# A change to a kernel

A Trainium2 kernel in Tile for eight cores. Each change is traced through the code before it is run; then its result is given, and at the end why.

## The inputs

From the reference program:

~~~python
kernel_name = 'mk_flamingo_gated_d1_seqx_r4_51d8a4'
~~~

The reference program's inputs, by name, type and shape, before any split over the cores:

~~~text
x: bfloat16 [16, 256, 256]
ctx_1024: bfloat16 [16, 256, 256]
g_xattn: bfloat16 [1]
g_ffn: bfloat16 [1]
L0_xattn_Wq: bfloat16 [256, 256]
L0_xattn_bq: bfloat16 [256]
L0_xattn_Wk: bfloat16 [256, 256]
L0_xattn_bk: bfloat16 [256]
L0_xattn_Wv: bfloat16 [256, 256]
L0_xattn_bv: bfloat16 [256]
L0_ffn_router_kernel_DE: bfloat16 [256, 8]
L0_ffn_kernel_gating_EDF: bfloat16 [8, 256, 512]
L0_ffn_kernel_up_EDF: bfloat16 [8, 256, 512]
L0_ffn_kernel_down_EFD: bfloat16 [8, 512, 256]
~~~

## The kernel

This version passes the check below.

~~~python
import concourse.bass as bass
import concourse.tile as tile
from concourse import mybir
from concourse.dve_ops import TENSOR_MUL_SAT
F32 = mybir.dt.float32
BF16 = mybir.dt.bfloat16
AF = mybir.ActivationFunctionType
OP = mybir.AluOpType
AX = mybir.AxisListType
PSUM = bass.MemoryType.PSUM
P = 128
D = 256
H = 16
HD = 16
E = 8
F = 512
C = 128
EPS = 1e-5
INF = float("inf")
def input_shard_spec():
    ax = ("core_a", "core_b", "hbm")
    return {"x": (ax, None, None), "ctx_1024": (ax, None, None)}
def kernel(tc, ins, outs):
    nc = tc.nc
    x, ctx = ins["x"], ins["ctx_1024"]
    out = outs[0]
    from contextlib import ExitStack
    I32 = mybir.dt.int32
    U32 = mybir.dt.uint32
    F16 = mybir.dt.float16
    ET = mybir.EngineType
    with ExitStack() as st:
        const = st.enter_context(tc.tile_pool(name="const", bufs=1))
        wpool = st.enter_context(tc.tile_pool(name="wpool", bufs=1))
        act = st.enter_context(tc.tile_pool(name="act", bufs=1))
        work = st.enter_context(tc.tile_pool(name="work", bufs=2))
        ps_m = st.enter_context(tc.tile_pool(name="ps_m", bufs=2, space=PSUM))
        ps_x = tc.tile_pool(name="ps_x", bufs=1, space=PSUM)
        ps_xp = ps_x.__enter__()
        def ctile(pool, shape, dt, name):
            return pool.tile(shape, dt, name=name, tag=name)
        def wtile(shape, dt, name, bufs=2):
            return work.tile(shape, dt, name=name, tag=name, bufs=bufs)
        def psum_m(shape, dt):
            return ps_m.tile(shape, dt, name="pm", tag="m")
        xbank = [ps_xp.tile([P, 512], F32, name=f"xb{i}", tag=f"xb{i}") for i in range(6)]
        xt = ctile(act, [P, 2, 2, D], BF16, "xt")
        ct = ctile(act, [P, 2, 2, D], BF16, "ct")
        bqrow = ctile(const, [1, D], BF16, "bqrow")
        bkrow = ctile(const, [1, D], BF16, "bkrow")
        gt = ctile(const, [P, 2], BF16, "gt")
        bvb = ctile(const, [P, D], BF16, "bvb")
        wr = ctile(const, [P, 2, E], BF16, "wr")
        w_in = {n: ctile(wpool, [P, 2, D], BF16, "raw" + n) for n in ("Wk", "Wq", "Wv")}
        wqT = ctile(wpool, [P, 2, D], BF16, "wqT")
        wkT = ctile(wpool, [P, 2, D], BF16, "wkT")
        wvT = ctile(wpool, [P, 2, D], BF16, "wvT")
        ident = ctile(const, [P, P], BF16, "ident")
        mhalf = ctile(const, [P, 2], F32, "mhalf")
        va = ctile(act, [P, 2, 2, H, HD + 1], BF16, "va")
        tg = ctile(const, [P, 2], F32, "tg")
        dume = ctile(const, [P, 1], F32, "dume")
        warm = ctile(const, [P, 512], BF16, "warm")
        bqk = ctile(const, [P, 4], F32, "bqk")
        hmask = ctile(const, [P, 8], F32, "hmask")
        mb0 = ctile(const, [P, 1], F32, "mb0")
        qraw = ctile(act, [P, 2, 2, 2 * P], BF16, "qraw")
        cT = ctile(act, [P, 2, 4, P], BF16, "cT")
        xnT = ctile(act, [P, 2, 4, P], BF16, "xnT")
        qT = ctile(act, [P, 2, 8, 2, 2 * P], BF16, "qT")
        kT = ctile(act, [P, 2, 2, 2 * P], BF16, "kT")
        x1 = ctile(act, [P, 2, 2, D], F32, "x1")
        mine = ctile(act, [P, 2, 2, D], BF16, "mine")
        xb = ctile(act, [P, 2, 2, D], F32, "xb")
        tbv = ctile(const, [P, D], F32, "tbv")
        identf = ctile(const, [P, P], F32, "identf")
        onesf = ctile(const, [P, P], F32, "onesf")
        tri = ctile(const, [P, P], BF16, "tri")
        ones = ctile(const, [P, P], BF16, "ones")
        iotac = ctile(const, [P, C, E], BF16, "iotac")
        iota8 = ctile(const, [P, E], F32, "iota8")
        wrc = ctile(const, [P, 2, E], F32, "wrc")
        wrf = ctile(const, [P, 2, E], F32, "wrf")
        den = ctile(act, [P, 2, 2, 2, 8], F32, "den")
        okm = ctile(act, [P, 1], BF16, "okm")
        nraw = ctile(act, [1, 2, E], F32, "nraw")
        code = ctile(act, [1, 2], I32, "code")
        codef = ctile(act, [1, 16], F32, "codef")
        codes = ctile(act, [1, 8, 16], F32, "codes")
        gcode = ctile(act, [1, 1], I32, "gcode")
        hTs = [ctile(act, [P, 4, C], BF16, f"hT{i}") for i in range(4)]
        V, A, T, G = nc.vector, nc.scalar, nc.tensor, nc.gpsimd
        MS = tc.manual_schedule(engines={ET.PE, ET.Activation, ET.DVE, ET.Pool, ET.SP})
        MS.__enter__()
        def ldw(eng, n):
            eng.dma_start(out=w_in[n][:], in_=ins["L0_xattn_" + n].rearrange("(k p) d -> p k d", p=P))
        def ldx(b):
            nc.sync.dma_start(out=xt[:, b], in_=x[b].rearrange("(p j) d -> p j d", j=2))
        def ldc(b):
            nc.sync.dma_start(out=ct[:, b], in_=ctx[b].rearrange("(p j) d -> p j d", j=2))
        V.memset(warm[:], 1.0)
        for h_ in hTs:
            V.memset(h_[:], 0.0)
        V.memset(dume[:], 0.0)
        ldx(0)
        ldw(A, "Wk")
        ldc(0)
        ldw(A, "Wq")
        G.memset(ident[:], 0.0)
        G.affine_select(out=ident[:], in_=ident[:], compare_op=OP.not_equal, fill=1.0, base=0,
                        pattern=[[-1, P]], channel_multiplier=1)
        G.memset(mhalf[:], -0.5)
        G.memset(hmask[:], 1.0)
        G.affine_select(out=hmask[:], in_=hmask[:], compare_op=OP.is_ge, fill=0.0, base=0,
                        pattern=[[-HD, 8]], channel_multiplier=1)
        G.affine_select(out=hmask[:], in_=hmask[:], compare_op=OP.is_ge, fill=0.0, base=HD - 1,
                        pattern=[[HD, 8]], channel_multiplier=-1)
        G.memset(va[:, :, :, :, HD:HD + 1], 1.0)
        G.tensor_copy(out=identf[:], in_=ident[:])
        G.memset(onesf[:], 1.0 / D)
        nc.sync.dma_start(out=bkrow[:], in_=ins["L0_xattn_bk"].rearrange("(o f) -> o f", o=1))
        nc.sync.dma_start(out=bqrow[:], in_=ins["L0_xattn_bq"].rearrange("(o f) -> o f", o=1))
        A.activation(dume[:], dume[:], AF.Exp)
        ldw(nc.sync, "Wv")
        nc.sync.dma_start(out=gt[:, 0:1], in_=ins["g_xattn"][:].partition_broadcast(P))
        ldx(1)
        nc.sync.dma_start(out=bvb[:], in_=ins["L0_xattn_bv"][:].partition_broadcast(P))
        ldc(1)
        nc.sync.dma_start(out=wr[:], in_=ins["L0_ffn_router_kernel_DE"].rearrange("(k p) e -> p k e", p=P))
        nc.sync.dma_start(out=gt[:, 1:2], in_=ins["g_ffn"][:].partition_broadcast(P))
        wg, wu, wd = [], [], []
        for e in range(E):
            g_ = ctile(wpool, [P, 2, F], BF16, f"wg{e}")
            u_ = ctile(wpool, [P, 2, F], BF16, f"wu{e}")
            d_ = ctile(wpool, [P, 4, D], BF16, f"wd{e}")
            nc.sync.dma_start(out=g_[:], in_=ins["L0_ffn_kernel_gating_EDF"][e].rearrange("(k p) f -> p k f", p=P))
            nc.sync.dma_start(out=u_[:], in_=ins["L0_ffn_kernel_up_EDF"][e].rearrange("(k p) f -> p k f", p=P))
            nc.sync.dma_start(out=d_[:], in_=ins["L0_ffn_kernel_down_EFD"][e].rearrange("(k p) d -> p k d", p=P))
            wg.append(g_)
            wu.append(u_)
            wd.append(d_)
        def vcopy(out, in_):
            V.tensor_copy(out=out, in_=in_)
        def acopy(out, in_):
            A.copy(out=out, in_=in_)
        def ln_stats(srcs, tagp):
            n = len(srcs)
            mv = wtile([P, n, 2], F32, "mv" + tagp)
            bs = wtile([P, n, 6], F32, "bs" + tagp)
            for i, s in enumerate(srcs):
                V.bn_stats(out=bs[:, i], in_=s)
            for i, s in enumerate(srcs):
                V.bn_aggr(out=mv[:, i, :], in_=bs[:, i])
            ve = wtile([P, n], F32, "ve" + tagp)
            V.tensor_scalar(out=ve[:], in0=mv[:, :, 1], scalar1=EPS, scalar2=None, op0=OP.add)
            rs = wtile([P, n], F32, "rs" + tagp)
            G.tensor_tensor(out=rs[:], in0=ve[:], in1=mhalf[:, 0:n], op=OP.pow)
            return mv, rs
        def ln_apply(dst, srcs, mv, rs, eng=None):
            for j, s in enumerate(srcs):
                (eng or V).tensor_scalar(out=dst[:, j], in0=s, scalar1=mv[:, j, 0:1], scalar2=rs[:, j:j + 1],
                                op0=OP.subtract, op1=OP.mult)
        def w_transposes(n, dst, ev):
            pt = psum_m([P, 2, D], BF16)
            for dk in range(2):
                for ek in range(2):
                    T.transpose(out=pt[:, dk, ek * P:(ek + 1) * P], in_=w_in[n][:, ek, dk * P:(dk + 1) * P],
                                identity=ident[:])
            ev(out=dst[:], in_=pt[:])
        def xpose(src, b, dst, ev):
            pt = psum_m([P, 2, 2, P], BF16)
            for j in range(2):
                for dk in range(2):
                    T.transpose(out=pt[:, dk, j], in_=src[:, j, dk * P:(dk + 1) * P], identity=ident[:])
            ev(out=dst[:, :, 2 * b:2 * b + 2], in_=pt[:])
        def wq_of(dk, g):
            return wqT[:, dk, g * P:(g + 1) * P]
        def wk_of(dk, g):
            return wkT[:, dk, g * P:(g + 1) * P]
        def proj(b, dst, w_of, src, alloc, g0, ng, engs):
            pp = alloc([P, ng, 2 * P], F32)
            for gg in range(ng):
                for dk in range(2):
                    T.matmul(pp[:, gg], lhsT=w_of(dk, g0 + gg), rhs=src[:, dk, 2 * b:2 * b + 2].rearrange("p j t -> p (j t)"),
                             start=(dk == 0), stop=(dk == 1))
            raw = qraw if dst is qT else kT
            for gg in range(len(engs)):
                g = g0 + gg
                c = g if dst is qT else 2 + g
                bias = bqk[:, c:c + 1]
                if engs[gg] == "v":
                    V.tensor_scalar(out=raw[:, b, g], in0=pp[:, gg], scalar1=bias, scalar2=None, op0=OP.add)
                else:
                    A.activation(raw[:, b, g], pp[:, gg], AF.Identity, bias=bias)
            return pp
        def qmask(b, vs, g=None, eng=None):
            for v in vs:
                gs = slice(0, 2) if g is None else g
                (eng or V).tensor_scalar(out=qT[:, b, v, gs], in0=qraw[:, b, gs], scalar1=hmask[:, v:v + 1],
                                         scalar2=None, op0=OP.mult)
        def vproj(b):
            pv = psum_m([P, 2, D], F32)
            for j in range(2):
                for dk in range(2):
                    T.matmul(pv[:, j], lhsT=cT[:, dk, 2 * b + j], rhs=wvT[:, dk], start=(dk == 0), stop=(dk == 1))
            o, i_ = va[:, b, :, :, 0:HD], pv[:].rearrange("p j (h i) -> p j h i", h=H)
            V.tensor_scalar(out=o, in0=i_, scalar1=tg[:, 0:1], scalar2=None, op0=OP.mult)
        for i in range(5):
            T.matmul(xbank[4][:], lhsT=warm[:, 0:P], rhs=warm[:], start=True, stop=True)
        def xtile(i, bf):
            t = xbank[i]
            return lambda shape, dt: t[:].rearrange("p (g t) -> p g t", g=2)[:, 0:shape[1]]
        mv0, rs0 = ln_stats([xt[:, 0, j] for j in range(2)], "1")
        G.memset(tri[:], 1.0)
        G.affine_select(out=tri[:], in_=tri[:], compare_op=OP.is_gt, fill=0.0, base=0,
                        pattern=[[1, P]], channel_multiplier=-1)
        G.affine_select(out=tri[:], in_=tri[:], compare_op=OP.not_equal, fill=512.0, base=0,
                        pattern=[[-1, P]], channel_multiplier=1)
        G.memset(ones[:], 1.0)
        G.iota(iotac[:], pattern=[[1, C], [0, E]], base=0, channel_multiplier=0, allow_small_or_imprecise_dtypes=True)
        G.iota(iota8[:], pattern=[[1, E]], base=0, channel_multiplier=0, allow_small_or_imprecise_dtypes=True)
        w_transposes("Wk", wkT, vcopy)
        xpose(ct[:, 0], 0, cT, acopy)
        w_transposes("Wq", wqT, acopy)
        pb = psum_m([P, 4, 2], BF16)
        for g in range(4):
            T.transpose(out=pb[:, g, 0:1], in_=(bqrow, bkrow)[g // 2][:, (g % 2) * P:(g % 2 + 1) * P],
                        identity=ident[0:1, 0:1])
        xn0 = wtile([P, 2, D], BF16, "xn")
        ln_apply(xn0, [xt[:, 0, j] for j in range(2)], mv0, rs0)
        vcopy(out=bqk[:], in_=pb[:, :, 0])
        V.tensor_tensor(out=mb0[:], in0=bqk[:, 0:1], in1=hmask[:, 0:1], op=OP.mult)
        proj(0, kT, wk_of, cT, xtile(2, 0), 0, 2, "aa")
        xpose(xn0, 0, xnT, vcopy)
        w_transposes("Wv", wvT, acopy)
        pq = proj(0, qT, wq_of, xnT, xtile(0, 0), 0, 1, "")
        pr_ = proj(0, qT, wq_of, xnT, xtile(3, 0), 0, 1, "")
        A.activation(qT[:, 0, 0, 0], pq[:, 0], AF.Identity, scale=hmask[:, 0:1], bias=mb0[:, 0:1])
        V.tensor_scalar(out=qT[:, 0, 1, 0], in0=pr_[:, 0], scalar1=bqk[:, 0:1], scalar2=hmask[:, 1:2],
                        op0=OP.add, op1=OP.mult)
        A.activation(qraw[:, 0, 0], pq[:, 0], AF.Identity, bias=bqk[:, 0:1])
        proj(0, qT, wq_of, xnT, xtile(1, 0), 1, 1, "v")
        qmask(0, range(2, 4), 0)
        A.activation(tg[:, 0:1], gt[:, 0:1], AF.Tanh)
        ps_x.__exit__(None, None, None)
        ps_o = st.enter_context(tc.tile_pool(name="ps_o", bufs=1, space=PSUM, reuse_waits="tile"))
        ps_s = tc.tile_pool(name="ps_s", bufs=2, space=PSUM, reuse_waits="tile")
        ps_sp = ps_s.__enter__()
        def psum_s(shape, dt=F32):
            return ps_sp.tile(shape, dt, name="sc", tag="sc")
        def psum_o(i):
            return ps_o.tile([P, 512], F32, name=f"po{i}", tag=f"po{i}")
        mv1 = {}
        po = {}
        def scores(b, hp):
            G_, v2 = divmod(hp, 4)
            sc = psum_s([P, 2, 2, 2 * P])
            for i in range(2):
                for kt in range(2):
                    T.matmul(sc[:, i, kt], lhsT=kT[:, b, G_, kt * P:(kt + 1) * P], rhs=qT[:, b, 2 * v2 + i, G_],
                             start=True, stop=True)
            pr = wtile([P, 2, 2, 2 * P], BF16, "pr", 6)
            A.activation(pr[:], sc[:], AF.Exp, scale=0.25)
            return pr
        def po_view(b, G_):
            if (b, G_) not in po:
                po[b, G_] = psum_o(G_)
            return po[b, G_][:, 0:2 * 8 * (HD + 1)].rearrange("p (j h i) -> p j h i", j=2, h=8)
        def av(b, hp, pr):
            G_, v2 = divmod(hp, 4)
            pov = po_view(b, G_)
            for i in range(2):
                h = 8 * G_ + 2 * v2 + i
                for j in range(2):
                    for kt in range(2):
                        T.matmul(pov[:, j, h % 8], lhsT=pr[:, i, kt, j * P:(j + 1) * P], rhs=va[:, b, kt, h],
                                 start=(kt == 0), stop=(kt == 1))
        def attn_out(b, G_):
            pov = po_view(b, G_)
            rl = wtile([P, 2, 8], F32, "rl")
            V.reciprocal(out=rl[:], in_=pov[:, :, :, HD])
            at = wtile([P, 2, 8, HD], F32, "at")
            V.tensor_tensor(out=at[:], in0=pov[:, :, :, 0:HD],
                            in1=rl[:].unsqueeze(3).to_broadcast([P, 2, 8, HD]), op=OP.mult)
            d0 = 8 * HD * G_
            V.tensor_tensor(out=x1[:, b, :, d0:d0 + 8 * HD], in0=at[:].rearrange("p j h i -> p j (h i)"),
                            in1=xb[:, b, :, d0:d0 + 8 * HD], op=OP.add)
            V.tensor_copy(out=den[:, b, G_], in_=pov[:, :, :, HD])
        def range_check():
            cl = wtile([P, 4 * H], F32, "cl")
            dv = den[:].rearrange("p b g j h -> p (b g j h)")
            V.tensor_scalar(out=cl[:], in0=dv, scalar1=1e-25, scalar2=1e25, op0=OP.max, op1=OP.min)
            V.tensor_tensor(out=cl[:], in0=cl[:], in1=dv, op=OP.is_equal)
            V.tensor_reduce(out=okm[:], in_=cl[:], axis=AX.X, op=OP.min)
        def flags():
            pk = psum_m([P, 1], F32)
            T.matmul(pk[:], lhsT=ones[:], rhs=okm[:], start=True, stop=True)
            f2 = wtile([1, 1], F32, "f2")
            nm = wtile([1, 2], F32, "nm")
            V.tensor_scalar(out=f2[:], in0=pk[0:1, :], scalar1=P - 0.5, scalar2=2.0, op0=OP.is_lt, op1=OP.mult)
            V.tensor_reduce(out=nm[:], in_=nraw[:], axis=AX.X, op=OP.max)
            V.tensor_scalar(out=code[:], in0=nm[:], scalar1=C + 0.5, scalar2=f2[:, 0:1], op0=OP.is_gt, op1=OP.add)
            V.tensor_reduce(out=codef[:], in_=code[:].unsqueeze(1).to_broadcast([1, 16, 2]), axis=AX.X, op=OP.max)
        def share_flags():
            cc.remote_dma_broadcast_einops(codes[:], codef[:], remote_sem=cc.sems[3], repeat="R p f -> S p R f")
        def any_flag():
            cc.wait_inc(cc.sems[3], 16, acquire=[codes[:]])
            V.tensor_reduce(out=gcode[:], in_=codes[:].rearrange("p r f -> p (r f)"), axis=AX.X, op=OP.max)
        def route_steps(b, big):
            R = {"b": b}
            def s0():
                ptf = psum_m([P, 2, 2, P], F32)
                for j in range(2):
                    for dk in range(2):
                        T.transpose(out=ptf[:, dk, j], in_=x1[:, b, j, dk * P:(dk + 1) * P], identity=identf[:])
                x1T = wtile([P, 2, 2, P], F32, "x1T")
                big(out=x1T[:], in_=ptf[:])
                R["x1T"] = x1T
            def s0b():
                R["mv"], R["rs"] = ln_stats([x1[:, b, j] for j in range(2)], "2")
            def logits(j):
                if j == 0:
                    R["pl"] = psum_m([P, 2, E], F32)
                for dk in range(2):
                    T.matmul(R["pl"][:, j], lhsT=R["x1T"][:, dk, j], rhs=wrc[:, dk], start=(dk == 0), stop=(dk == 1))
            def s1a():
                logits(0)
            def s1():
                logits(1)
                pl = R["pl"]
                lg = wtile([P, 2, E], F32, "lg")
                vcopy(out=lg[:], in_=pl[:])
                mx = wtile([P, 2, 8], F32, "mx")
                ix = wtile([P, 2, 8], U32, "ix")
                for j in range(2):
                    V.max(out=mx[:, j], in_=lg[:, j])
                for j in range(2):
                    V.max_index(out=ix[:, j], in_max=mx[:, j], in_values=lg[:, j])
                ixf = wtile([P, 2, 2], F32, "ixf")
                vcopy(out=ixf[:], in_=ix[:, :, 0:2])
                E12 = wtile([P, 2, 2, E], F32, "E12")
                V.tensor_tensor(out=E12[:].rearrange("p j k e -> p (j k) e"),
                                in0=iota8[:].unsqueeze(1).to_broadcast([P, 4, E]),
                                in1=ixf[:].rearrange("p j k -> p (j k)").unsqueeze(2).to_broadcast([P, 4, E]),
                                op=OP.is_equal)
                m2 = wtile([P, 2, E], BF16, "m2")
                V.tensor_tensor(out=m2[:], in0=E12[:, :, 0], in1=E12[:, :, 1], op=OP.add)
                zz = wtile([P, 2, 8], F32, "zz")
                G.tensor_tensor(out=zz[:], in0=mx[:], in1=mx[:, :, 0:1].to_broadcast([P, 2, 8]), op=OP.subtract)
                G.tensor_tensor(out=zz[:], in0=zz[:], in1=R["rs"][:].unsqueeze(2).to_broadcast([P, 2, 8]), op=OP.mult)
                hi = wtile([P, 2, D], BF16, "hi", 4)
                ln_apply(hi, [x1[:, b, j] for j in range(2)], R["mv"], R["rs"], G)
                R.update(m2=m2, E12=E12, hi=hi, zz=zz)
            def s2():
                m2 = R["m2"]
                pp = psum_m([P, 3, E], F32)
                T.matmul(pp[:, 0], lhsT=tri[:], rhs=m2[:, 0], start=True, stop=True)
                T.matmul(pp[:, 1], lhsT=ones[:], rhs=m2[:, 0], start=True, stop=False)
                T.matmul(pp[:, 1], lhsT=tri[:], rhs=m2[:, 1], start=False, stop=True)
                for j in range(2):
                    T.matmul(pp[:, 2], lhsT=ones[:], rhs=m2[:, j], start=(j == 0), stop=(j == 1))
                pos = wtile([P, 2, E], BF16, "pos")
                V.tensor_scalar(out=pos[:], in0=pp[:, 0:2], scalar1=-512.0, scalar2=None, op0=OP.add)
                nn = wtile([1, E], I32, "nn")
                V.tensor_copy(out=nraw[:, b], in_=pp[0:1, 2])
                V.tensor_scalar(out=nn[:], in0=pp[0:1, 2], scalar1=1.0, scalar2=float(C), op0=OP.max, op1=OP.min)
                S = wtile([P, 2, C, E], BF16, "S")
                for j in range(2):
                    V.tensor_tensor(out=S[:, j], in0=iotac[:], in1=pos[:, j].unsqueeze(1).to_broadcast([P, C, E]),
                                    op=OP.is_equal)
                R.update(pos=pos, nn=nn, S=S)
            def s3():
                tz = wtile([P, 2, 8], F32, "tz")
                A.activation(tz[:], R["zz"][:], AF.Tanh, scale=0.5)
                R["tz"] = tz
            def s3b():
                tz = R["tz"]
                dn = wtile([P, 2, 8], F32, "dn")
                V.tensor_scalar(out=dn[:], in0=tz[:], scalar1=-1.0, scalar2=1.0, op0=OP.mult, op1=OP.add)
                V.reciprocal(out=dn[:], in_=dn[:])
                es = wtile([P, 2, 8], F32, "es")
                V.scalar_tensor_tensor(out=es[:], in0=tz[:], scalar=1.0, in1=dn[:], op0=OP.add, op1=OP.mult)
                p1 = wtile([P, 2], F32, "p1")
                V.tensor_reduce(out=p1[:], in_=es[:], axis=AX.X, op=OP.add)
                V.reciprocal(out=p1[:], in_=p1[:])
                dd = wtile([P, 2], F32, "dd")
                V.scalar_tensor_tensor(out=dd[:], in0=es[:, :, 1], scalar=-1.0, in1=p1[:], op0=OP.add, op1=OP.mult)
                R["dd"] = dd
            def s4():
                th = wtile([P, 2], F32, "th")
                A.activation(th[:], R["dd"][:], AF.Tanh, scale=-0.5)
                w12 = wtile([P, 2, 2], F32, "w12")
                G.tensor_scalar(out=w12[:, :, 0], in0=th[:], scalar1=0.5, scalar2=0.5, op0=OP.mult, op1=OP.add)
                G.tensor_scalar(out=w12[:, :, 1], in0=th[:], scalar1=-0.5, scalar2=0.5, op0=OP.mult, op1=OP.add)
                wa = wtile([P, 2, 2, E], F32, "wa")
                G.tensor_tensor(out=wa[:].rearrange("p j k e -> p (j k) e"),
                                in0=R["E12"][:].rearrange("p j k e -> p (j k) e"),
                                in1=w12[:].rearrange("p j k -> p (j k)").unsqueeze(2).to_broadcast([P, 4, E]),
                                op=OP.mult)
                wt = wtile([P, 2, E], BF16, "wt", 4)
                G.tensor_tensor(out=wt[:], in0=wa[:, :, 0], in1=wa[:, :, 1], op=OP.add)
                R["wt"] = wt
            return R, [s0, s1, s2, s3, s3b, s4, s0b, s1a]
        def gather(R, eg, evs):
            R["xg"] = wtile([P, 2, E, C], BF16, "xg")
            for m in range(2):
                pg = psum_m([P, 4, C], F32)
                for j in range(2):
                    T.matmul(pg[:], lhsT=R["hi"][:, j, m * P:(m + 1) * P],
                             rhs=R["S"][:, j, :, 4 * eg:4 * eg + 4].rearrange("p c e -> p e c"),
                             start=(j == 0), stop=(j == 1))
                evs[m](out=R["xg"][:, m, 4 * eg:4 * eg + 4], in_=pg[:])
        def gather_f():
            for m in range(2):
                for j in range(2):
                    T.matmul(fbank[1][m][:], lhsT=R0["hi"][:, j, m * P:(m + 1) * P],
                             rhs=R0["S"][:, j, :, 4:8].rearrange("p c e -> p e c"), start=(j == 0), stop=(j == 1))
        def evac_f(m):
            acopy(out=R0["xg"][:, m, 4:8], in_=fbank[1][m][:])
        gb = []
        def open_g():
            gb.append(psum_o(1))
            T.matmul(gb[0][:], lhsT=warm[:, 0:P], rhs=warm[:], start=True, stop=True)
        def gather_n(R, eg, m, ev):
            if "xg" not in R:
                R["xg"] = wtile([P, 2, E, C], BF16, "xg")
            pg = gb[0][:].rearrange("p (e c) -> p e c", e=4)
            for ei in range(4):
                e = 4 * eg + ei
                for j in range(2):
                    T.matmul(pg[:, ei].shape_from_register(R["sh"][e]), lhsT=R["hi"][:, j, m * P:(m + 1) * P],
                             rhs=R["S"][:, j, :, e].shape_from_register(R["sg"][e]),
                             start=(j == 0), stop=(j == 1))
            ev(out=R["xg"][:, m, 4 * eg:4 * eg + 4], in_=pg)
        def weigh(R, j):
            V.tensor_tensor(out=R["S"][:, j], in0=R["S"][:, j],
                            in1=R["wt"][:, j].unsqueeze(1).to_broadcast([P, C, E]), op=OP.mult)
        def scat_t(R, eg):
            if eg == 0:
                R["ST"] = wtile([P, E, 2, P], BF16, "ST")
            pt = psum_m([P, 4, 2, P], BF16)
            for ei in range(4):
                for j in range(2):
                    T.transpose(out=pt[:, ei, j], in_=R["S"][:, j, :, 4 * eg + ei], identity=ident[:])
            acopy(out=R["ST"][:, 4 * eg:4 * eg + 2], in_=pt[:, 0:2])
            vcopy(out=R["ST"][:, 4 * eg + 2:4 * eg + 4], in_=pt[:, 2:4])
        K = {}
        def shape_consts():
            for eng, vals in ((T, (1, E)), (A, (1, 4, C, C + 8)), (V, (1, 4, C, C + 8))):
                for v in vals:
                    K[eng, v] = eng.to_reg(v)
        def counts(R, eng, et):
            _, regs = nc.values_load_multi_w_load_instructions(
                R["nn"][0:1, 0:E], engines=[et], min_val=1, max_val=C,
                skip_runtime_bounds_check_because="clamped to [1, C] where it is computed")
            return regs
        def shapes(eng, first, regs, step, num, stride):
            k = lambda v: K[eng, v]
            sh = [eng.shape_register(first + e) for e in range(E)]
            for q in range(0, E, 4):
                eng.move_shape(sh[q:q + 4], [[(k(step), r), (k(stride), k(num)), (k(1), k(1)), (k(1), k(1))]
                                             for r in regs[q:q + 4]])
            return sh
        def counts_pe(R):
            regs = counts(R, T, ET.PE)
            R["sh"] = shapes(T, 8 * R["b"], regs, 1, 1, 1)
            R["sg"] = shapes(T, 16 + 8 * R["b"], regs, E, 1, 1)
        def counts_ew(R, eng, et):
            regs = counts(R, eng, et)
            for pad in range(2):
                R[eng, pad] = shapes(eng, 16 * pad + 8 * R["b"], regs, 1, 4, C + 8 * pad)
        def ffn_in(R, e):
            pgu = fbank[e % 2]
            for gu, w in ((0, wg), (1, wu)):
                for f in range(4):
                    for dk in range(2):
                        o, r = pgu[gu][:, f], R["xg"][:, dk, e]
                        o, r = o.shape_from_register(R["sh"][e]), r.shape_from_register(R["sh"][e])
                        T.matmul(o, lhsT=w[e][:, dk, f * P:(f + 1) * P], rhs=r, start=(dk == 0), stop=(dk == 1))
            sg = wtile([P, 4, C + 8], BF16, "sg", 3)[:, :, 0:C]
            rg = lambda eng, pad: R[eng, pad][e]
            A.activation(sg.shape_from_register(rg(A, 1)), pgu[0][:].shape_from_register(rg(A, 0)), AF.Silu)
            hT = hTs[e % 4]
            V.custom_op(TENSOR_MUL_SAT, out=hT[:].shape_from_register(rg(V, 0)),
                        in0=pgu[1][:].shape_from_register(rg(V, 0)), in1=sg.shape_from_register(rg(V, 1)),
                        s0=INF, s1=-INF)
            return hT
        def ffn_out(R, e, hT):
            if e == 0:
                R["ys"] = wtile([P, E, D], BF16, "ys")
            py = psum_m([P, D], F32)
            for f in range(4):
                T.matmul(py[:], lhsT=hT[:, f], rhs=wd[e][:, f], start=(f == 0), stop=(f == 3))
            A.copy(out=R["ys"][:, e], in_=py[:])
        def scatter(R, e):
            if e == 0:
                R["pf"] = psum_o(R["b"])
            for j in range(2):
                T.matmul(R["pf"][:, j * D:(j + 1) * D], lhsT=R["ST"][:, e, j], rhs=R["ys"][:, e],
                         start=(e == 0 and j == 0), stop=(e == E - 1), skip_group_check=True)
        def finish(b, R):
            for j in range(2):
                V.scalar_tensor_tensor(out=mine[:, b, j], in0=R["pf"][:, j * D:(j + 1) * D], scalar=tg[:, 1:2], in1=x1[:, b, j],
                                       op0=OP.mult, op1=OP.add)
        def stage_weights(e):
            g_, u_, d_ = wtile([P, 2, F], BF16, "sw_g", 1), wtile([P, 2, F], BF16, "sw_u", 1), wtile([P, 4, D], BF16, "sw_d", 1)
            one = bass.ds(e, 1)
            nc.sync.dma_start(out=g_[:], in_=ins["L0_ffn_kernel_gating_EDF"][one].rearrange("o (k p) f -> p (o k) f", p=P))
            nc.sync.dma_start(out=u_[:], in_=ins["L0_ffn_kernel_up_EDF"][one].rearrange("o (k p) f -> p (o k) f", p=P))
            nc.sync.dma_start(out=d_[:], in_=ins["L0_ffn_kernel_down_EFD"][one].rearrange("o (k p) d -> p (o k) d", p=P))
            return g_, u_, d_
        def swiglu(ws, xin, k):
            pgu = fbank[k]
            for gu in range(2):
                for f in range(4):
                    for dk in range(2):
                        T.matmul(pgu[gu][:, f], lhsT=ws[gu][:, dk, f * P:(f + 1) * P], rhs=xin[:, dk],
                                 start=(dk == 0), stop=(dk == 1))
            sg = wtile([P, 4, C], BF16, "sgr", 1)
            A.activation(sg[:], pgu[0][:], AF.Silu)
            hT = wtile([P, 4, C], BF16, "hTr", 1)
            V.tensor_tensor(out=hT[:], in0=pgu[1][:], in1=sg[:], op=OP.mult)
            py = psum_m([P, D], F32)
            for f in range(4):
                T.matmul(py[:], lhsT=hT[:, f], rhs=ws[2][:, f], start=(f == 0), stop=(f == 3))
            return py
        def overflow(b, R):
            mxn = wtile([1, 8], F32, "mxn")
            mxi = wtile([1, 8], U32, "mxi")
            V.max(out=mxn[:], in_=nraw[:, b])
            V.max_index(out=mxi[:], in_max=mxn[:], in_values=nraw[:, b])
            ni = wtile([1, 8], I32, "ni")
            V.tensor_copy(out=ni[:], in_=mxn[:])
            ei = wtile([1, 8], I32, "ei")
            V.tensor_copy(out=ei[:], in_=mxi[:])
            for k in range(3):
                n = nc.values_load(ni[0:1, k:k + 1], min_val=0, max_val=2 * P,
                                   skip_runtime_bounds_check_because="counts of 256 tokens")
                with tc.If(n > C):
                    e = nc.values_load(ei[0:1, k:k + 1], min_val=0, max_val=E - 1,
                                       skip_runtime_bounds_check_because="index of one of E values")
                    ws = stage_weights(e)
                    pc = wtile([P, 2], F32, "pc")
                    wc = wtile([P, 2], BF16, "wc")
                    V.tensor_scalar(out=pc[:], in0=R["pos"][:, :, bass.ds(e, 1)].rearrange("p j o -> p (j o)"),
                                    scalar1=-float(C), scalar2=None, op0=OP.add)
                    V.tensor_copy(out=wc[:], in_=R["wt"][:, :, bass.ds(e, 1)].rearrange("p j o -> p (j o)"))
                    S2 = wtile([P, 2, C], BF16, "S2")
                    ST2 = wtile([P, 2, P], BF16, "ST2")
                    xg2 = wtile([P, 2, C], BF16, "xg2")
                    for j in range(2):
                        V.tensor_scalar(out=S2[:, j], in0=iotac[:, :, 0], scalar1=pc[:, j:j + 1], scalar2=None,
                                        op0=OP.is_equal)
                    pg = psum_m([P, 2, C], F32)
                    for m in range(2):
                        for j in range(2):
                            T.matmul(pg[:, m], lhsT=R["hi"][:, j, m * P:(m + 1) * P], rhs=S2[:, j],
                                     start=(j == 0), stop=(j == 1))
                    acopy(out=xg2[:], in_=pg[:])
                    pw = psum_m([P, 1], F32)
                    for j in range(2):
                        T.matmul(pw[:], lhsT=S2[:, j], rhs=wc[:, j:j + 1], start=(j == 0), stop=(j == 1))
                    ws2 = wtile([P, 1], F32, "ws2")
                    vcopy(out=ws2[:], in_=pw[:])
                    pt = psum_m([P, 2, P], BF16)
                    for j in range(2):
                        T.transpose(out=pt[:, j], in_=S2[:, j], identity=ident[:])
                    vcopy(out=ST2[:], in_=pt[:])
                    py = swiglu(ws, xg2, 0)
                    ys2 = wtile([P, D], BF16, "ys2")
                    A.activation(ys2[:], py[:], AF.Copy, scale=ws2[:, 0:1])
                    pa = psum_m([P, 2, D], F32)
                    for j in range(2):
                        T.matmul(pa[:, j], lhsT=ST2[:, j], rhs=ys2[:], start=True, stop=True)
                    for j in range(2):
                        V.scalar_tensor_tensor(out=mine[:, b, j], in0=pa[:, j], scalar=tg[:, 1:2], in1=mine[:, b, j],
                                               op0=OP.mult, op1=OP.add)
        def safe_attention():
            qv, kv = qT[:].rearrange("p b v g t -> p (b v g) t"), kT[:].rearrange("p b g t -> p (b g) t")
            vv = va[:].rearrange("p b kt h i -> p kt b h i")
            with tc.For_i(0, 2, 1) as b:
                with tc.For_i(0, 8, 1) as v:
                    for G_ in range(2):
                        qc, kc = wtile([P, 2 * P], BF16, "qc"), wtile([P, 2 * P], BF16, "kc")
                        vcopy(out=qc[:], in_=qv[:, bass.ds(b * 16 + v * 2 + G_, 1)].rearrange("p o t -> p (o t)"))
                        vcopy(out=kc[:], in_=kv[:, bass.ds(b * 2 + G_, 1)].rearrange("p o t -> p (o t)"))
                        hd = v + 8 * G_
                        for j in range(2):
                            ps = psum_m([P, 2 * P], F32)
                            T.matmul(ps[:], lhsT=qc[:, j * P:(j + 1) * P], rhs=kc[:], start=True, stop=True)
                            nm = wtile([P, 1], F32, "rnm")
                            V.tensor_reduce(out=nm[:], in_=ps[:], axis=AX.X, op=OP.max)
                            V.tensor_scalar(out=nm[:], in0=nm[:], scalar1=-0.25, scalar2=None, op0=OP.mult)
                            ex = wtile([P, 2, P], BF16, "rex")
                            A.activation(ex[:], ps[:].rearrange("p (k t) -> p k t", k=2), AF.Exp, scale=0.25,
                                         bias=nm[:, 0:1])
                            pt = psum_m([P, 2, P], BF16)
                            for kt in range(2):
                                T.transpose(out=pt[:, kt], in_=ex[:, kt], identity=ident[:])
                            pT = wtile([P, 2, P], BF16, "rpT")
                            vcopy(out=pT[:], in_=pt[:])
                            pv = psum_m([P, HD + 1], F32)
                            for kt in range(2):
                                T.matmul(pv[:], lhsT=pT[:, kt],
                                         rhs=vv[:, kt, bass.ds(b, 1), bass.ds(hd, 1)].rearrange("p o q i -> p (o q i)"),
                                         start=(kt == 0), stop=(kt == 1))
                            rl = wtile([P, 1], F32, "rrl")
                            V.reciprocal(out=rl[:], in_=pv[:, HD:HD + 1])
                            xo = x1[:, bass.ds(b, 1), j, bass.ds(hd * HD, HD)].rearrange("p o i -> p (o i)")
                            xi = xb[:, bass.ds(b, 1), j, bass.ds(hd * HD, HD)].rearrange("p o i -> p (o i)")
                            V.scalar_tensor_tensor(out=xo, in0=pv[:, 0:HD], scalar=rl[:, 0:1], in1=xi,
                                                   op0=OP.mult, op1=OP.add)
        def dense_experts(b):
            hiT = wtile([P, 2, 2, P], BF16, "hiT", 1)
            wts = wtile([P, 2, E], F32, "wts", 1)
            acc = wtile([P, 2, D], F32, "acc", 1)
            R, rs_ = route_steps(b, vcopy)
            rs_[0]()
            rs_[6]()
            rs_[7]()
            rs_[1]()
            rs_[3]()
            rs_[4]()
            rs_[5]()
            vcopy(out=wts[:], in_=R["wt"][:])
            for j in range(2):
                pt = psum_m([P, 2, P], BF16)
                for dk in range(2):
                    T.transpose(out=pt[:, dk], in_=R["hi"][:, j, dk * P:(dk + 1) * P], identity=ident[:])
                vcopy(out=hiT[:, j], in_=pt[:])
            V.memset(acc[:], 0.0)
            with tc.For_i(0, E, 1) as e:
                ws = stage_weights(e)
                we = wtile([P, 2], F32, "we")
                vcopy(out=we[:], in_=wts[:, :, bass.ds(e, 1)].rearrange("p j o -> p (j o)"))
                for j in range(2):
                    py = swiglu(ws, hiT[:, j], j)
                    V.scalar_tensor_tensor(out=acc[:, j], in0=py[:], scalar=we[:, j:j + 1], in1=acc[:, j],
                                           op0=OP.mult, op1=OP.add)
            for j in range(2):
                V.scalar_tensor_tensor(out=mine[:, b, j], in0=acc[:, j], scalar=tg[:, 1:2], in1=x1[:, b, j],
                                       op0=OP.mult, op1=OP.add)
        def load_code(at):
            return nc.values_load(at, min_val=0, max_val=3,
                                  skip_runtime_bounds_check_because="a sum of 2 * (0 or 1) and 0 or 1")
        def rare(b, R):
            cv = load_code(code[0:1, b:b + 1])
            with tc.If(cv > 0):
                with tc.If(cv < 2) as cmp:
                    overflow(b, R)
                with cmp.Else():
                    if b == 0:
                        safe_attention()
                    dense_experts(b)
        from concourse.libnrt import ArmIdentity
        from concourse.kernels.custom_comms.operand import get_peer_info
        pa_of = {}
        for q in range(128):
            a = ArmIdentity(q, n=128)
            pa_of[a.logical] = a.pa
        every = ctile(act, [P, 2, 8, 2, D], BF16, "every")
        ov = out.rearrange("(r b) (p j) d -> b p r j d", b=2, j=2)
        def send(b, parts, cc, sems, enter):
            for arm in tc.SwitchCoreId(engines=[ET.Pool, ET.SP], n=128):
                rank = arm.logical % 8
                base = arm.logical - rank
                if rank:
                    info = get_peer_info(arm.pa, pa_of[base])
                    for sem, js in zip(sems, parts):
                        cc.remote_dma(every[:, b, rank, js], mine[:, b, js],
                                      remote_sem=sem, pid=info.peer_pid, routing_id=info.peer_routing_id,
                                      dma_engine_mask=info.peer_dma_mask)
                else:
                    if enter:
                        cc.wait_entry_barrier(synchronizes=[])
                    nc.sync.dma_start(out=ov[b][:, 0], in_=mine[:, b])
                    total = sum(bin(get_peer_info(pa_of[base + r], arm.pa).peer_dma_mask).count("1")
                                for r in range(1, 8))
                    for sem, js in zip(sems, parts):
                        cc.wait_inc(sem, total, acquire=[every[:, b, 1:8, js]])
                        nc.sync.dma_start(out=ov[b][:, 1:8, js], in_=every[:, b, 1:8, js])
        def b1_stats():
            mv1["s"] = ln_stats([xt[:, 1, j] for j in range(2)], "1")
        def b1_xn():
            mv1["xn"] = wtile([P, 2, D], BF16, "xn")
            ln_apply(mv1["xn"], [xt[:, 1, j] for j in range(2)], *mv1["s"])
        def xb_prep():
            G.tensor_scalar(out=tbv[:], in0=bvb[:], scalar1=tg[:, 0:1], scalar2=None, op0=OP.mult)
            for b in range(2):
                for j in range(2):
                    G.tensor_tensor(out=xb[:, b, j], in0=xt[:, b, j], in1=tbv[:], op=OP.add)
            G.tensor_copy(out=wrf[:], in_=wr[:])
        def router_centre():
            pwm = psum_m([P, E], F32)
            for dk in range(2):
                T.matmul(pwm[:], lhsT=onesf[:], rhs=wrf[:, dk], start=(dk == 0), stop=(dk == 1))
            V.tensor_tensor(out=wrc[:], in0=wrf[:], in1=pwm[:].unsqueeze(1).to_broadcast([P, 2, E]), op=OP.subtract)
        R0, r0 = route_steps(0, vcopy)
        R1, r1 = route_steps(1, acopy)
        def p1(dst, w_of, src, engs):
            return lambda: proj(1, dst, w_of, src, psum_m, 0, 2, engs)
        def dummy(b, G_, n=1):
            def f():
                for _ in range(n):
                    po_view(b, G_)
                    T.matmul(po[b, G_][:, 272:512], lhsT=warm[:, 0:P], rhs=warm[:, 0:240], start=True, stop=True)
            return f
        def c_a(R):
            return lambda: counts_ew(R, A, ET.Activation)
        def c_v(R):
            return lambda: counts_ew(R, V, ET.DVE)
        fbank = []
        def open_f():
            A.activation(dume[:], dume[:], AF.Silu)
            A.activation(tg[:, 1:2], gt[:, 1:2], AF.Tanh)
            ps_s.__exit__(None, None, None)
            ps_f = st.enter_context(tc.tile_pool(name="ps_f", bufs=1, space=PSUM, reuse_waits="tile"))
            fbank.extend([ps_f.tile([P, 4, C], F32, name=f"f{i}{k}", tag=f"f{i}{k}") for k in range(2)]
                         for i in range(2))
        fill = {
            0: [lambda: qmask(0, range(4, 8), 0), lambda: qmask(0, range(4, 8), 1, G), lambda: qmask(0, range(0, 4), 1),
                lambda: vproj(0)],
            1: [b1_stats, lambda: xpose(ct[:, 1], 1, cT, vcopy), xb_prep, b1_xn],
            3: [p1(kT, wk_of, cT, "vv")],
            4: [lambda: xpose(mv1["xn"], 1, xnT, vcopy)],
            5: [lambda: attn_out(0, 0), p1(qT, wq_of, xnT, "vv"), lambda: qmask(1, range(0, 4), 0),
                lambda: qmask(1, range(4, 8), 1, G)],
            6: [lambda: vproj(1)],
            7: [lambda: qmask(1, range(4, 8), 0)],
            8: [lambda: attn_out(0, 1), router_centre, lambda: qmask(1, range(0, 2), 1)],
            9: [r0[0], r0[6], lambda: qmask(1, range(2, 4), 1)],
            10: [r0[7], r0[1]],
            12: [r0[2]],
            13: [lambda: attn_out(1, 0)],
            14: [lambda: counts_pe(R0), c_a(R0), c_v(R0), open_f],
            15: [lambda: gather(R0, 0, (vcopy, vcopy)), gather_f, lambda: evac_f(0)],
        }
        avs = {2: (0, 1), 3: (2,), 4: (3,), 5: (4,), 6: (5,), 7: (6,), 8: (7,), 9: (8,), 10: (9,), 11: (10,), 12: (11,), 13: (12,), 14: (13,), 15: (14,)}
        shape_consts()
        prs = {}
        N = 16
        prs[0] = scores(0, 0)
        for p in range(N):
            if p + 1 < N:
                prs[p + 1] = scores((p + 1) // 8, (p + 1) % 8)
            for q in avs.get(p, ()):
                av(q // 8, q % 8, prs.pop(q))
            for f in fill.get(p, ()):
                f()
        av(1, 7, prs.pop(15))
        RR = (R0, R1)
        mfill = {
            0: [lambda: evac_f(1), lambda: attn_out(1, 1), r0[3]],
            1: [r0[4]],
            3: [lambda: weigh(R0, 0)],
            4: [lambda: weigh(R0, 1)],
            5: [lambda: scat_t(R0, 0), r1[3]],
            6: [lambda: counts_pe(R1), lambda: scat_t(R0, 1), c_a(R1), r1[4]],
            7: [lambda: gather_n(R1, 0, 1, acopy), c_v(R1), r1[5], range_check],
            8: [lambda: gather_n(R1, 1, 1, acopy), flags, lambda: weigh(R1, 0)],
            9: [lambda: weigh(R1, 1)],
            10: [lambda: scat_t(R1, 0)],
            11: [lambda: scat_t(R1, 1)],
        }
        mpost = {
            2: [r1[0], r0[5], r1[6]],
            3: [r1[7], r1[1], open_g],
            4: [r1[2]],
            6: [lambda: gather_n(R1, 0, 0, acopy)],
            7: [lambda: gather_n(R1, 1, 0, acopy)],
        }
        sfill = {3: (), 4: (), 5: (), 6: (0, 1), 7: (2, 3), 8: (4, 5), 9: (6,)}
        hs = {}
        for s in range(2 * E + 3):
            if s == 10:
                cm = tc.collective(replica_groups=[list(range(8))], shared_outs=[every[:], codes[:]], sems=4)
                cc = cm.__enter__()
                share_flags()
            if s == 16:
                any_flag()
            if s == 17:
                gv = load_code(gcode[0:1, 0:1])
            if s < 2 * E:
                hs[s] = ffn_in(RR[s // E], s % E)
            for f in mfill.get(s, ()):
                f()
            if 0 <= s - 2 < 2 * E:
                ffn_out(RR[(s - 2) // E], (s - 2) % E, hs.pop(s - 2))
            for f in mpost.get(s, ()):
                f()
            for q in sfill.get(s, (s - 3,) if s >= 3 else ()):
                scatter(RR[q // E], q % E)
                if q == E - 1:
                    finish(0, R0)
                    MS.__exit__(None, None, None)
                    send(0, [slice(0, 2)], cc, cc.sems[0:1], True)
                    MS = tc.manual_schedule(engines={ET.PE, ET.Activation, ET.DVE, ET.Pool, ET.SP})
                    MS.__enter__()
        finish(1, R1)
        MS.__exit__(None, None, None)
        send(1, [slice(0, 1), slice(1, 2)], cc, cc.sems[1:3], True)
        cm.__exit__(None, None, None)
        with tc.If(gv > 0, preferred_fallthrough_block=False):
            rare(0, R0)
            rare(1, R1)
            with tc.collective(replica_groups=[list(range(8))], shared_outs=[every[:]], sems=2) as cc:
                for b in range(2):
                    send(b, [slice(0, 2)], cc, cc.sems[b:b + 1], b == 0)
~~~

## The check

Each version is built for the chip and then run in the instruction-level simulator with its race detector on. The run must end, and the outputs must be finite and agree with the reference within bounds. A version can fail by a data race, a semaphore race, a deadlock, NaN or inf, wrong values, a read of memory that it has not written, or a refusal by the build. The simulator fills memory that was never written with NaN and refuses most reads of bytes that still belong to an earlier tile. Tile gives a tile its slot at its first write; tiles of one tag take their slots in the order in which the code first writes them, while other ready work may be reordered; a deadlock over slots is found when the kernel is built.

## Change 1, to the kernel above

~~~diff
--- before.py
+++ after.py
@@ -733,7 +733,7 @@
             12: [r0[2]],
             13: [lambda: attn_out(1, 0)],
             14: [lambda: counts_pe(R0), c_a(R0), c_v(R0), open_f],
-            15: [lambda: gather(R0, 0, (vcopy, vcopy)), gather_f, lambda: evac_f(0)],
+            15: [lambda: gather(R0, 0, (vcopy, vcopy)), gather_f, lambda: evac_f(0), lambda: attn_out(1, 1)],
         }
         avs = {2: (0, 1), 3: (2,), 4: (3,), 5: (4,), 6: (5,), 7: (6,), 8: (7,), 9: (8,), 10: (9,), 11: (10,), 12: (11,), 13: (12,), 14: (13,), 15: (14,)}
         shape_consts()
@@ -750,24 +750,24 @@
         av(1, 7, prs.pop(15))
         RR = (R0, R1)
         mfill = {
-            0: [lambda: evac_f(1), lambda: attn_out(1, 1), r0[3]],
+            0: [lambda: evac_f(1), r1[0], r1[6], r0[3]],
             1: [r0[4]],
-            3: [lambda: weigh(R0, 0)],
+            2: [r0[5]],
+            3: [lambda: weigh(R0, 0), open_g],
             4: [lambda: weigh(R0, 1)],
-            5: [lambda: scat_t(R0, 0), r1[3]],
-            6: [lambda: counts_pe(R1), lambda: scat_t(R0, 1), c_a(R1), r1[4]],
-            7: [lambda: gather_n(R1, 0, 1, acopy), c_v(R1), r1[5], range_check],
-            8: [lambda: gather_n(R1, 1, 1, acopy), flags, lambda: weigh(R1, 0)],
+            5: [lambda: counts_pe(R1), lambda: scat_t(R0, 0), c_a(R1), r1[3]],
+            6: [lambda: gather_n(R1, 0, 1, acopy), lambda: scat_t(R0, 1), c_v(R1), r1[4]],
+            7: [lambda: gather_n(R1, 1, 1, acopy), r1[5], range_check],
+            8: [flags, lambda: weigh(R1, 0)],
             9: [lambda: weigh(R1, 1)],
             10: [lambda: scat_t(R1, 0)],
             11: [lambda: scat_t(R1, 1)],
         }
         mpost = {
-            2: [r1[0], r0[5], r1[6]],
-            3: [r1[7], r1[1], open_g],
-            4: [r1[2]],
-            6: [lambda: gather_n(R1, 0, 0, acopy)],
-            7: [lambda: gather_n(R1, 1, 0, acopy)],
+            2: [r1[7], r1[1]],
+            3: [r1[2]],
+            5: [lambda: gather_n(R1, 0, 0, acopy)],
+            6: [lambda: gather_n(R1, 1, 0, acopy)],
         }
         sfill = {3: (), 4: (), 5: (), 6: (0, 1), 7: (2, 3), 8: (4, 5), 9: (6,)}
         hs = {}
~~~

### Trace

1. The diff, hunk by hunk.
 - Hunk 1, `fill[15]`: appends `attn_out(1, 1)` after `evac_f(0)`. It touches PSUM tag `po1` (tile `po[1, 1]`), work tags `rl` and `at`, `x1[:, 1, :, 128:256]` and `den[:, 1, 1]`.
 - Hunk 2, `mfill[0]`: drops `attn_out(1, 1)`, adds `r1[0]` (PSUM tag `m`, `x1T`) and `r1[6]` (`mv2`, `bs2`, `ve2`, `rs2`).
 - `mfill[2]`: new, takes `r0[5]`. `mfill[3]`: gains `open_g` (tag `po1`).
 - `mfill[5]` to `mfill[8]`: `counts_pe(R1)`, `c_a(R1)`, `c_v(R1)`, two `gather_n` calls and `scat_t` move; `r1[3]`, `r1[4]`, `r1[5]` keep their trips.
 - `mpost`: `r1[7], r1[1]` move to 2, `r1[2]` to 3, and the `gather_n(..., 0, ...)` calls to 5 and 6.

2. The producers of `po[1, 1]`. In `av`, `G_, v2 = divmod(hp, 4)` and `h = 8 * G_ + 2 * v2 + i`, writing `pov[:, j, h % 8]`. For batch 1, hp 4 writes head columns 0 and 1, hp 5 writes 2 and 3, hp 6 writes 4 and 5, hp 7 writes 6 and 7. The global index is q = 8 + hp, so these are q = 12, 13, 14, 15.

3. When those q run. `avs` gives `13: (12,)`, `14: (13,)`, `15: (14,)`. No entry lists 15. The last one is the line after the loop, `av(1, 7, prs.pop(15))`. On trip p = 15 the loop issues no scores (16 < 16 is false), then `av(1, 6, ...)`, then the entries of `fill[15]`. Question: are heads 6 and 7 written before the moved `attn_out(1, 1)` reads them?

4. The reader. `attn_out(1, 1)` obtains the existing `po[1, 1]` and issues `V.reciprocal(out=rl[:], in_=pov[:, :, :, HD])` over j = 0, 1 and h = 0 to 7. `V.tensor_tensor(out=at[:], in0=pov[:, :, :, 0:HD], ...)` also covers all eight heads, and `V.tensor_copy(out=den[:, b, G_], ...)` reads the sums again. Column layout: j step is 8 x 17 = 136 fp32, h step 17. Heads 6 and 7 are columns 102 to 135 for j = 0 and 238 to 271 for j = 1. Their sums lie at 118, 135, 254 and 271.

5. Does any earlier line write those columns of this tile? `dummy` writes columns 272 to 511 and stands in no `fill` list, so it adds nothing. The matmuls of hp 4, 5 and 6 write columns 0 to 101 and 136 to 237 only. `gather_f` and `evac_f` use `fbank`. The only writer of the needed columns is `av(1, 7)`, traced after the read. Dependency tracking follows code order, so it turns that later write into a write after the read; it cannot hold the read back for a future writer.

6. Could the manual schedule swap them? The read on Vector comes first in the code and overlaps the later TensorE write; the tracked order puts the write behind the read. No line asks for the reverse. Manual scheduling therefore offers no rescue.

7. What lies in those bytes at the read? Tag `po1` has `bufs=1`. Its former tile is `po[0, 1]`, written by `av(0, 4..7)` and read by `attn_out(0, 1)` at p = 8. `po[1, 1]` takes the same 2 KiB slot at its first write, `av(1, 4)` on p = 13. Columns 102 to 135 and 238 to 271 then still hold the products of batch 0, heads 14 and 15. The Trainium skill's PSUM page states that `first_mm` clears bits, not data, so `start=True` leaves the old numbers in place. The access is thus a read of bytes belonging to an earlier tile, and the check says that most such reads are refused. Were it let through, batch 1 would take batch 0's attention for heads 14 and 15, finite and wrong.

8. Remaining moves: `r1[0]` and `r1[6]`. Both read `x1[:, 1]`, whose halves come from `attn_out(1, 0)` at p = 13 and the moved call at p = 15. Both writes precede them in code, so existence of a writer is settled, though heads 14 and 15 carry bad content.

9. `r0[5]` at trip 2. It needs `R["dd"]` from `r0[4]` (trip 1) and `R["E12"]` from `r0[1]` (p = 10). It precedes `r1[1]` in `mpost[2]`, which fills the second of two `E12` slots. `weigh(R0, 0)` at trip 3 finds `wt`. This closes.

10. Router order for batch 1. `r1[7]` creates `R["pl"]`, needing `R["x1T"]` from trip 0 and `wrc` from p = 8; `r1[1]` follows, needing `R["rs"]` from `r1[6]`. `r1[2]` at `mpost[3]` gives `S`, `nn` and `nraw[:, 1]`. `counts_pe(R1)` and `c_a(R1)` at trip 5 and `c_v(R1)` at trip 6 then load `nn`. `ffn_in(R1, 0)` at trip 8 finds every register, closed by these positions.

11. `open_g` at `mfill[3]` takes the `po1` slot after the last accesses of `po[1, 1]`, which include `av(1, 7)` before trip 0. `gather_n(R1, 0, 0)` at `mpost[5]` follows `counts_pe(R1)`; eg 0 m 1 at trip 6, eg 1 m 0 at `mpost[6]` and eg 1 m 1 at `mfill[7]` follow in turn. All four reads of `xg` begin at trip 8. `R1["pf"]` takes `po1` at trip 11, after these evacuations. No slot cycle appears: each later first write waits for instructions already traced.

12. `range_check` at trip 7 still follows all four `den` writes, and `r1[3]`, `r1[4]`, `r1[5]` keep the order of `zz`, `tz`, `dd`. These close.

13. Weighing. The certain fault on every schedule is the Vector read of `pov[:, :, :, HD]` for heads 6 and 7 ahead of their sole producer. It involves ordered accesses, so it is no race, and it adds no wait cycle. The forecast is a refused read of PSUM bytes still holding `po[0, 1]`; wrong values are what would remain if the refusal did not cover those bytes.

Verdict before the run: it reads memory that it has not written, or goes out of bounds (chance of passing: 3 in 100).

### Result

The version read memory that it had not written, or went out of bounds.

~~~text
concourse.bass_interp.WorkerFailure: Worker process crashed during simulation: 1 (exit code 1), 2 (exit code 1), 3 (exit code 1), 4 (exit code 1), 5 (exit code 1), 6 (exit code 1), 7 (exit code 1), 8 (exit code 1)
Worker 1 raised RuntimeError: Attempt to read data for psum tensor po1_720 (id: 40) accessed memory that's potentially conflicting with
- po1_497 (line 252, id: 24)
(The other workers' errors are in this exception's `raised`, and on stderr.)
~~~

## Trying a fix

Step 7 found this fault: `po1_720` (id 40) is `po[1, 1]`, and `po1_497` (line 252, id 24) is its slot's former tile `po[0, 1]`. The repair must place `attn_out(1, 1)` after `av(1, 7, prs.pop(15))` and before `r1[0]` and `r1[6]`, hence in `mfill[0]`.

~~~diff
--- before.py
+++ after.py
@@ -734,5 +734,5 @@
             13: [lambda: attn_out(1, 0)],
             14: [lambda: counts_pe(R0), c_a(R0), c_v(R0), open_f],
-            15: [lambda: gather(R0, 0, (vcopy, vcopy)), gather_f, lambda: evac_f(0), lambda: attn_out(1, 1)],
+            15: [lambda: gather(R0, 0, (vcopy, vcopy)), gather_f, lambda: evac_f(0)],
         }
         avs = {2: (0, 1), 3: (2,), 4: (3,), 5: (4,), 6: (5,), 7: (6,), 8: (7,), 9: (8,), 10: (9,), 11: (10,), 12: (11,), 13: (12,), 14: (13,), 15: (14,)}
@@ -751,5 +751,5 @@
         RR = (R0, R1)
         mfill = {
-            0: [lambda: evac_f(1), r1[0], r1[6], r0[3]],
+            0: [lambda: evac_f(1), lambda: attn_out(1, 1), r1[0], r1[6], r0[3]],
             1: [r0[4]],
             2: [r0[5]],
~~~

All eight heads of `po[1, 1]` are then written before they are read, and both halves of `x1[:, 1]` before `r1[0]` and `r1[6]` use them. No tile is added. The remaining risk is the earlier batch 1 routing and gathers, which the failed run never reached: tag `m` has two slots and `gb` is evacuated before each reuse. In code order every producer precedes its reader, so a pass is expected. Chance of passing: 90 in 100.

The patched version passed the check.

The run confirms that `attn_out(1, 1)` back in `mfill[0]` closes the fault, and that the batch 1 moves kept from the change pass with it; the patched version was not run on a chip. The patch cures the fault and gives up the early place in `fill[15]`. The cause's "hence in `mfill[0]`" is too narrow: a plain call right after `av(1, 7, prs.pop(15))` meets both its conditions.

## Why change 1 failed

The deciding rule, that most reads of bytes that still belong to an earlier tile are refused, comes from the stated check. Before the change the call stood in `mfill[0]`, behind `av(1, 7, ...)` in the code. The message does not name the instruction; the reciprocal is likely, being the first read that covers heads 6 and 7. A chip would be harmed: the code orders the read before the only producer, so batch 1 would take batch 0's values for heads 14 and 15 (not run).

The trace in hindsight. Steps 3 to 5 decided it, and they hold; recounting the strides 136 and 17 gives the same columns. The message settles step 13's doubt whether the refusal covers those bytes: it does. Step 1 is wrong on one point that the verdict does not rest on: it lists `scat_t` among the moved calls, but `scat_t(R0, 0)` stays at trip 5 and `scat_t(R0, 1)` at trip 6; only the calls around them change. Step 11's "four reads of `xg`" are four writes by `gather_n`; the reads are those of `ffn_in`, from trip 8 on. The slot, register and order checks of steps 9 to 12 are borne out as far as the patched version, which keeps those moves, passes. The trace named no second fault, and the runs showed none.

To carry over. When a consumer is moved into a software-pipelined loop's fill list, list which trip issues each of its producers, including any drained after the loop, and check that the last one precedes the read of the whole tile.
